# A change to a kernel

A Trainium2 kernel in raw Bass. Each change is traced through the code before it is run; then its result is given, and at the end why.

## The inputs

From the reference program:

~~~python
kernel_name = 'mk_decoder_preln_d1_seqx_r4_104d21'
~~~

The reference program's inputs, by name, type and shape:

~~~text
x: float32 [8, 512, 256]
ctx_1024: float32 [8, 512, 256]
mask_BxSxS2_ik1: int32 [8, 512, 512]
L0_attn_ln_g: float32 [256]
L0_attn_ln_b: float32 [256]
L0_attn_w_qkvb: float32 [256, 1024]
L0_attn_b_qkvb: float32 [1024]
L0_attn_w_out: float32 [256, 256]
L0_attn_b_out: float32 [256]
L0_xattn_gamma: float32 [256]
L0_xattn_beta: float32 [256]
L0_ffn_ln_g: float32 [256]
L0_ffn_ln_b: float32 [256]
L0_ffn_w1: float32 [1024, 256]
L0_ffn_w2: float32 [256, 1024]
~~~

## The kernel

This version passes the check below. Parts that the changes do not touch are left out, as marked.

~~~python
import math
from contextlib import ExitStack
import numpy as np
import concourse.bass as bass
from concourse import mybir
F32 = mybir.dt.float32
BF16 = mybir.dt.bfloat16
I32 = mybir.dt.int32
ALU = mybir.AluOpType
ACT = mybir.ActivationFunctionType
AX = mybir.AxisListType
P = 128
B, S, D = 8, 512, 256
NH, HD = 16, 16
NW = S // P
NT = B * NW
DC = D // P
FF = 1024
FC = FF // P
CH = 8
NCH = P // CH
HE = HD + 1
SEG = 128
LN_EPS = 1e-5
NORM_EPS = 1e-6
NEG = -9000000000000000.0
ROUND = 12582912.0
BITS = 31
def quantile_ranks(n):
    at = np.float32(1.0 - 0.005) * np.float32(n - 1)
    low, high = np.floor(at), np.ceil(at)
    weight = np.float32(at - low)
    return n - int(low), n - int(high), float(np.float32(1) - weight), float(weight)
class Chain:
    def __init__(self, engine, sem):
        self.engine, self.sem, self.k = engine, sem, 0
    def issue(self, instruction):
        self.k += 1
        instruction.then_inc(self.sem, 1)
        return self.k
    def need(self, place):
        self.engine.wait_ge(self.sem, place)
    def __call__(self, instruction):
        self.need(self.issue(instruction))
    def restart(self):
        self.engine.sem_clear(self.sem)
        self.k = 0
def decoder(nc, x, ctx, mask, ln_g, ln_b, w_qkvb, b_qkvb, w_out, b_out, x_gamma, x_beta,
# ... lines 49 to 53 left out
    def row(v):
        return v.rearrange("(a n) -> a n", a=1)
    def column(v):
        return v.rearrange("(c p) -> p c", p=P)
    def everywhere(v):
        return v.rearrange("(a n) -> a n", a=1).broadcast_to([P, v.shape[0]])
    with ExitStack() as stack:
        def sb(name, shape, dt=F32):
            return stack.enter_context(nc.sbuf_tensor(name, shape, dt))
        def sem(name):
            return stack.enter_context(nc.semaphore(name))
        xs = sb("xs", [P, NT, D])
        ident = sb("ident", [P, P])
        ident_b = sb("ident_b", [P, P], BF16)
        ones = sb("ones", [P, P])
# ... lines 69 to 82 left out
        nT = [sb(f"nT{k}", [P, DC, P]) for k in range(2)]
        ARENA = NT * FF
        arena = sb("arena", [P, ARENA])
        at = [0]
        def take(n):
            at[0] += n
            assert at[0] <= ARENA
            return arena[:, at[0] - n:at[0]]
        projn = take(3 * B * D).rearrange("p (s b n) -> p s b n", s=3, b=B)
# ... lines 92 to 101 left out
        un = take(P * HD)
        att = take(NH * P)
        sq_tmp = uscaled
        wraw = [arena[:, k * 2 * FF:(k + 1) * 2 * FF].rearrange("p (c n) -> p c n", c=(FC, DC)[k]) for k in range(2)]
        at[0] = 0
# ... lines 107 to 118 left out
        at[0] = 0
        g = take(NT * FF).rearrange("p (n f) -> p n f", n=NT)
        y = arena[:, ARENA - NT * D:ARENA].rearrange("p (n d) -> p n d", n=NT)
        WORK = 7744
        work = sb("work", [P, WORK])
        def take_work(n):
            at[0] += n
            assert at[0] <= WORK, at[0]
            return work[:, at[0] - n:at[0]]
        at[0] = 0
        wq_s = take_work(DC * 4 * D).rearrange("p (c n) -> p c n", c=DC)
        wo_s = take_work(DC * D).rearrange("p (c n) -> p c n", c=DC)
        bias_s = take_work(4 * D)
        qT = take_work(DC * 2 * P).rearrange("p (h e t) -> p h e t", h=DC, e=2)
        kT = take_work(DC * P).rearrange("p (h t) -> p h t", h=DC)
        kst = take_work(D)
        sblk = take_work(B * DC * P).rearrange("p (b h n) -> p b h n", b=B, h=DC)
        sraw = take_work(D)
        same_head = take_work(P)
        on = take_work(D)
        kk_c = [take_work(CH) for _ in range(2)]
        err = [take_work(HD) for _ in range(2)]
        dif = [take_work(HD) for _ in range(2)]
        probe, pool_probe = (take_work(1)[0:1, :] for _ in range(2))
        oT = take_work(D).rearrange("p (c n) -> p c n", c=DC)
# ... lines 144 to 147 left out
        at[0] = 0
# ... lines 149 to 152 left out
        hqT = [take_work(FF // 2).bitcast(BF16) for _ in range(2)]
        junk = take_work(NT * FF // SEG * 2).bitcast(mybir.dt.uint8)
        m8 = [take_work(8 * FC) for _ in range(2)]
        v_i = sb("v_i", [P, 1], I32)
        c_i = sb("c_i", [P, 1], I32)
        bit_i = sb("bit_i", [P, 1], I32)
        keep_i = sb("keep_i", [P, 1], I32)
        cnt = sb("cnt", [P, 1])
        acc = sb("acc", [P, 1])
        acc2 = sb("acc2", [P, 2])
        row2b = sb("row2b", [1, 2])
        flag2 = sb("flag2", [P, 2], I32)
        top2 = sb("top2", [P, 2])
        row2 = sb("row2", [1, 2])
        lowv = sb("lowv", [P, 1])
        amax = sb("amax", [P, 1])
        sq_s = sb("sq_s", [P, 2])
        deq = sb("deq", [P, 2])
        flag = sb("flag", [P, 2], I32)
        ps = [stack.enter_context(nc.psum_tensor(f"ps{k}", [P, 512], F32)) for k in range(4)]
        psT = [stack.enter_context(nc.psum_tensor(f"psT{k}", [P, 512], F32)) for k in range(2)]
        psX = stack.enter_context(nc.psum_tensor("psX", [P, 512], F32))
        psY = stack.enter_context(nc.psum_tensor("psY", [P, 512], F32))
        psO = [psX[:, 0:D], psY[:, 0:D]]
        turn_ps, sw_ps, qk_ps, o_ps = psT[0], psT[1], psY, psX
# ... lines 178 to 182 left out
         upd_out, up_ready, un_T, un_out, kn_copied) = [sem(n) for n in (
             "biases_ready xn_ready xn_T nT_ready nT_used proj_out head_T heads_out knorm_done staged chunk_done "
             "upd_out up_ready un_T un_out kn_copied").split()]
        (qk_out, kst_ready, s_mm, s_out, s_masked, s_added, att_mm, att_out, att_masked, o_mm, on_ready, on_T,
         oT_ready, xr_ready, w_mm, x_out) = [sem(n) for n in (
             "qk_out kst_ready s_mm s_out s_masked s_added att_mm att_out att_masked o_mm on_ready on_T "
             "oT_ready xr_ready w_mm x_out").split()]
        ctx_in = [sem(f"ctx_in{k}") for k in range(2)]
        (b_done, ctx_T, ctxT_ready, q_ready, q_T, qT_ready, logit_mm, logit_ready, prob_ready,
# ... lines 192 to 203 left out
        scale_ready = [sem(f"scale_ready{k}") for k in range(2)]
        C = 2
        block = stack.enter_context(nc.Block())
        def settle(engine, n=7):
            engine.wait_ge(consts, n)
        def flat(ap):
            return ap.rearrange("p a n -> p (a n)")
        @block.sync
        def _(sp):
            for w in range(NW):
                sp.dma_start(xs[:, w * B:(w + 1) * B, :], x_v[:, w]).then_inc(x_in, 16)
            sp.dma_start(wq_s, w_qkvb.rearrange("(c p) n -> p c n", p=P)).then_inc(w_in, 16)
            sp.dma_start(wo_s, w_out.rearrange("(c p) n -> p c n", p=P)).then_inc(w_in, 16)
            sp.dma_start(bias_s[0:1, 0:3 * D], row(b_qkvb)[:, D:4 * D]).then_inc(w_in, 16)
            sp.dma_start(bias_s[0:1, 3 * D:4 * D], row(b_out)).then_inc(w_in, 16)
            for c in range(DC):
                sp.dma_start(lng_s[:, c:c + 1], ln_g[c * P:(c + 1) * P].rearrange("(p a) -> p a", a=1)).then_inc(w_in, 16)
                sp.dma_start(lnb_s[:, c:c + 1], ln_b[c * P:(c + 1) * P].rearrange("(p a) -> p a", a=1)).then_inc(w_in, 16)
                sp.dma_start(qb_s[:, c:c + 1], b_qkvb[c * P:(c + 1) * P].rearrange("(p a) -> p a", a=1)).then_inc(w_in, 16)
                sp.dma_start(kb_s[:, c:c + 1], b_qkvb[D + c * P:D + (c + 1) * P].rearrange("(p a) -> p a", a=1)).then_inc(w_in, 16)
            sp.dma_start(wraw[0], w1.rearrange("(c p) n -> p c n", p=P)).then_inc(wraw_in, 16)
            sp.dma_start(wraw[1], w2.rearrange("(c p) n -> p c n", p=P)).then_inc(wraw_in, 16)
            sp.wait_ge(x_out, NT + C)
            for t, vec in ((xg_s, x_gamma), (xb_s, x_beta), (fg_s, f_g), (fb_s, f_b)):
                sp.dma_start(t[:, :], everywhere(vec)).then_inc(const_in, 16)
            with sp.Fori(0, B // 2) as bp:
                for k in range(2):
                    b = bp * 2 + k
                    sp.wait_ge(b_done, b - 1 + C)
                    sp.dma_start(ctx_s[k], ctx_v[:, bass.ds(b, 1)].rearrange("p a k d -> p (a k) d")).then_inc(ctx_in[k], 16)
                    sp.dma_start(mask_s[k], mask_v[:, bass.ds(b, 1)].rearrange("p a w t -> p (a w) t")).then_inc(ctx_in[k], 16)
            with sp.Fori(0, NW) as w:
                with sp.Fori(0, B) as b:
                    sp.wait_ge(out_ready, w * B + b + 1 + C)
                    sp.dma_start(out_v[:, bass.ds(w, 1), bass.ds(b, 1)].rearrange("p a c d -> p (a c) d"),
                                 xs[:, bass.ds(w * B + b, 1), :]).then_inc(stored, 16)
            sp.wait_ge(stored, 16 * NT)
        @block.gpsimd
        def _(pool):
            nc.gpsimd.memset(ident[:, :], 0.0).then_inc(pool_own, 1)
            nc.gpsimd.memset(ones[:, :], 1.0).then_inc(consts, 1)
            nc.gpsimd.memset(nstate, 0.0).then_inc(consts, 1)
            nc.gpsimd.memset(upd_c[1], 0.0).then_inc(consts, 1)
            nc.gpsimd.memset(hk[:, (2 * P - 1) * HD:], 0.0).then_inc(consts, 1)
            nc.gpsimd.memset(sblk.rearrange("p b h n -> p (b h n)"), 0.0).then_inc(consts, 1)
            nc.gpsimd.memset(same_head, 1.0).then_inc(pool_own, 1)
            pool.wait_ge(pool_own, 2)
            blocks = same_head.rearrange("p (h i) -> p h i", h=NH // DC)
            nc.gpsimd.affine_select(out=blocks, in_=blocks, compare_op=ALU.is_ge, fill=0.0, base=0,
                                    pattern=[[-HD, NH // DC], [0, HD]], channel_multiplier=1).then_inc(pool_own, 1)
            pool.wait_ge(pool_own, 3)
            nc.gpsimd.affine_select(out=blocks, in_=blocks, compare_op=ALU.is_ge, fill=0.0, base=HD - 1,
                                    pattern=[[HD, NH // DC], [0, HD]], channel_multiplier=-1).then_inc(pool_own, 1)
            nc.gpsimd.affine_select(out=ident[:, :], in_=ident[:, :], compare_op=ALU.not_equal, fill=1.0,
                                    base=0, pattern=[[-1, P]], channel_multiplier=1).then_inc(consts, 1)
            pool.wait_ge(consts, 6)
            nc.gpsimd.tensor_copy(ident_b[:, :], ident[:, :]).then_inc(consts, 1)
            pool.wait_ge(pool_own, 4)
            G = nc.gpsimd
            for s in (staged, upd_out, s_added):
# ... lines 264 to 266 left out
            def stage(p, c):
                G.tensor_copy(key_c[p], hk[:, bass.ds(c * (CH * HD), CH * HD)])
                G.tensor_copy(beta_c[p], hb[:, bass.ds(c * (CH * HD), CH * HD)])
                G.tensor_copy(kk_c[p], hg[:, bass.ds(c * CH, CH)])
                own(G.tensor_copy(prods[p][:, :, :, HD:HE].rearrange("p t i j -> p (t i j)"),
                                  hv[:, bass.ds(c * (CH * HD), CH * HD)]))
                pool.sem_inc(staged, 1)
            def after_chunk(w, cp, p, more):
                g = w * NCH + cp * 2 + p
                pool.wait_ge(chunk_done, g + 1)
                own(G.tensor_copy(hv[:, bass.ds((g % (2 * NCH)) * (CH * HD), CH * HD)], upd_c[p]))
                pool.sem_inc(upd_out, 1)
                if more:
                    stage(p, (g + 2) % (2 * NCH))
            def tile_masks(o):
                pool.wait_ge(att_out, 4 * o + 8)
                own(G.tensor_copy(pool_probe, same_head[0:1, 0:1]))
                heads = att.rearrange("p (h t) -> p h t", h=NH)
                G.affine_select(out=heads, in_=heads, compare_op=ALU.is_ge, fill=0.0, base=0,
                                pattern=[[0, NH], [1, P]], channel_multiplier=-1).then_inc(att_masked, 1)
                pool.wait_ge(s_out, o + 1)
                both = sraw.rearrange("p (h n) -> p h n", h=DC)
                own(G.tensor_tensor(both, both, same_head.rearrange("p (a n) -> p a n", a=1).broadcast_to([P, DC, P]),
                                    ALU.mult))
                b = bass.ds(o % B, 1)
                old = sblk[:, b].rearrange("p a h n -> p (a h) n")
                G.tensor_tensor(old, old, both, ALU.add).then_inc(s_added, 1)
            def window_done(w):
                pool.wait_ge(un_T, w * 4 + C)
                G.tensor_tensor(uscaled.rearrange("p (t i) -> p t i", i=HD), hv[:, bass.ds((w % 2) * (P * HD), P * HD)].rearrange("p (t i) -> p t i", i=HD),
                                hr[:, bass.ds((w % 2) * P, P)].rearrange("p (t i) -> p t i", i=1).broadcast_to([P, P, HD]),
                                ALU.mult).then_inc(up_ready, 1)
                pool.wait_ge(up_ready, w + 1)
            def window(w, masks, last):
                first = 0
# ... lines 302 to 328 left out
        def shared_lanes(q, par):
            kept = (hk, hv, hb)[q // 4][:, bass.ds(par * (P * HD), P * HD)]
            d = 4 * (q % 4)
            return kept.rearrange("p (t n) -> p t n", n=HD)[:, :, d:d + 4]
        @block.scalar
        def _(act):
            A = nc.scalar
            own = Chain(act, act_own)
            for s in (nT_ready, proj_out, qk_out, on_ready, x_out, qT_ready, prob_ready, probT_ready, hqT_ready,
                      gabs, gq_ready, gqT_ready):
                act.sem_inc(s, C)
            for q in range(8):
# ... lines 341 to 343 left out
                else:
                    dst = flat(w2t[:, 2 * (q - 4):2 * (q - 4) + 2, :])
                A.activation(dst, ps[q % 4][:, :], ACT.Copy).then_inc(tern_out, 1)
            def root(number, n):
                act.wait_ge(sqrt_in, number)
                A.activation(tmp[1][:, 0:n], tmp[0][:, 0:n], ACT.Sqrt).then_inc(roots, 1)
            root(1, NT)
            root(2, NT)
            act.wait_ge(w_in, 16 * 12)
            act.wait_ge(biases_ready, 1)
            act.sem_inc(att_out, 4)
            def norm_and_turn(i, q, k):
                act.wait_ge(xn_T, q - 1 + C)
                settle(act, 1)
                A.activation(xn[k][:, :], flat(xs[:, bass.ds(i, 1), :]), ACT.Identity,
                             bias=mean[:, bass.ds(i, 1)], scale=scale1[:, bass.ds(i, 1)]).then_inc(xn_ready, 1)
            def scaled_by_feature(q, k):
                act.wait_ge(xn_T, q + 1 + C)
                act.wait_ge(nT_used, q - 1 + C)
                for c in range(DC):
                    last = A.activation(nT[k][:, c, :], turn_ps[:, c * P:(c + 1) * P], ACT.Identity,
                                        bias=lnb_s[:, c:c + 1], scale=lng_s[:, c:c + 1])
                last.then_inc(nT_ready, 1)
            def project(w, q0):
                with act.Fori(0, B // 2) as bp:
                    for k in range(2):
                        i, q = w * B + bp * 2 + k, q0 + bp * 2 + k
                        norm_and_turn(i, q, k)
                        scaled_by_feature(q, k)
                        act.wait_ge(nT_used, q + 1 + C)
                        settle(act, 2)
                        b = bass.ds(bp * 2 + k, 1)
                        A.activation(projn[:, 0:2, b, :].rearrange("p s a n -> p s (a n)"),
                                     ps[2 * k][:, :].rearrange("p (s n) -> p s n", s=2), ACT.Copy)
                        A.activation(flat(projn[:, 2, b, :]), ps[2 * k + 1][:, 0:D], ACT.Sigmoid).then_inc(proj_out, 1)
            def heads(w):
                for q in range(12):
                    act.wait_ge(head_T, w * 12 + q + 1)
                    settle(act, 1 + q % 6)
                    A.activation(shared_lanes(q, w % 2), ps[q % 4][:, :].rearrange("p (d t) -> p t d", d=4),
                                 ACT.Copy).then_inc(heads_out, 1)
                act.wait_ge(sqrt_in, 2 + w + 1)
                A.activation(tmp[1][:, :], tmp[0][:, :], ACT.Sqrt).then_inc(roots, 1)
            def outputs(w, q0):
                for q in range(4):
                    act.wait_ge(un_T, w * 4 + q + 1 + C)
                    A.activation(un.rearrange("p (n d) -> p n d", d=HD)[:, :, 4 * q:4 * q + 4],
                                 ps[q][:, :].rearrange("p (d n) -> p n d", d=4), ACT.Copy).then_inc(un_out, 1)
                def queries_and_keys(o):
                    for hc in range(DC):
                        for e in range(2):
                            A.activation(qT[:, hc, e, :], qk_ps[:, hc * P:(hc + 1) * P], ACT.Identity,
                                         bias=qbias[:, hc, e:e + 1], scale=parity[:, e:e + 1])
                        last = A.activation(kT[:, hc, :], qk_ps[:, (DC + hc) * P:(DC + hc + 1) * P], ACT.Identity,
                                            bias=kb_s[:, hc:hc + 1])
                    last.then_inc(qk_out, 1)
                def tile(b, k, ahead=2):
                    o, q = w * B + b, q0 + b
                    for r in range(4):
                        act.wait_ge(att_mm, 4 * o + r + 1)
                        A.activation(att[:, r * 512:(r + 1) * 512], ps[r][:, :], ACT.Copy).then_inc(att_out, 1)
                    act.wait_ge(s_mm, o + C)
                    A.activation(kst, flat(kn[:, bass.ds(b, 1), :]), ACT.Copy).then_inc(kst_ready, 1)
                    if ahead > 0:
                        scaled_by_feature(q + 1, 1 - k)
                    A.activation(xn[k][:, :], flat(xs[:, bass.ds(o, 1), :]), ACT.Identity,
                                 bias=shift1[:, bass.ds(o, 1)], scale=rstd[:, bass.ds(o, 1)]).then_inc(xr_ready, 1)
                    if ahead > 0:
                        act.wait_ge(nT_used, q + 2 + C)
                        queries_and_keys(o + 1)
                    act.wait_ge(o_mm, o + 1)
                    A.activation(on, o_ps[:, 0:D], ACT.Copy).then_inc(on_ready, 1)
                    act.wait_ge(on_T, o + 1)
                    A.activation(flat(oT), turn_ps[:, 0:D], ACT.Copy).then_inc(oT_ready, 1)
                    if ahead > 1:
                        norm_and_turn(o + 2, q + 2, k)
                    act.wait_ge(s_mm, o + 1 + C)
                    act.wait_ge(s_added, o + C)
                    A.activation(sraw, o_ps[:, 0:D], ACT.Copy).then_inc(s_out, 1)
                    act.wait_ge(w_mm, o + 1)
                    own(A.activation(probe, sw_ps[0:1, 0:1], ACT.Copy))
                    A.activation(flat(xs[:, bass.ds(o, 1), :]), sw_ps[:, 0:D], ACT.Copy).then_inc(x_out, 1)
                norm_and_turn(w * B, q0, 0)
                scaled_by_feature(q0, 0)
                norm_and_turn(w * B + 1, q0 + 1, 1)
                act.wait_ge(nT_used, q0 + 1 + C)
                queries_and_keys(w * B)
                with act.Fori(0, B // 2 - 1) as bp:
                    own.restart()
                    for k in range(2):
                        tile(bp * 2 + k, k)
                own.restart()
                tile(B - 2, 0, ahead=1)
                tile(B - 1, 1, ahead=0)
            project(0, 0)
            heads(0)
            with act.Fori(1, NW) as w:
                own.restart()
                act.wait_ge(proj_out, w * B + C)
                settle(act, 1)
                own(A.activation(kn.rearrange("p b n -> p (b n)"), projn[:, 0].rearrange("p b n -> p (b n)"), ACT.Copy))
# ... lines 445 to 503 left out
        def _(v):
            V = nc.vector
# ... lines 506 to 508 left out
            def newton(dst, t, r, m, chain=own):
                chain(V.reciprocal(dst, r))
                chain(V.tensor_tensor(m, dst, dst, ALU.mult))
                chain(V.tensor_tensor(m, m, t, ALU.mult))
                chain(V.tensor_scalar(m, m, -0.5, 1.5, ALU.mult, ALU.add))
                chain(V.tensor_tensor(dst, dst, m, ALU.mult))
            T = [t[:, 0:NT] for t in tmp]
            def inv_sqrt(dst, var, number):
                V.tensor_scalar(T[0], var, LN_EPS, None, ALU.add).then_inc(sqrt_in, 1)
                v.wait_ge(roots, number)
                newton(dst, T[0], T[1], T[3])
            def tile_stats(src):
                with v.Fori(0, NT) as n:
                    own.restart()
                    own(V.bn_stats(flat(stats[:, bass.ds(n, 1), :]), flat(src[:, bass.ds(n, 1), :])))
                own.restart()
            def mean_var(mu, var, m):
                a, b = stats[:, :, 1], stats[:, :, 4]
                own(V.tensor_tensor(mu, a, b, ALU.add))
                own(V.tensor_scalar(mu, mu, 0.5, None, ALU.mult))
                own(V.tensor_tensor(m, a, b, ALU.subtract))
                own(V.tensor_tensor(m, m, m, ALU.mult))
                own(V.tensor_tensor(var, stats[:, :, 2], stats[:, :, 5], ALU.add))
                own(V.tensor_scalar(m, m, 0.25, None, ALU.mult))
                own(V.tensor_scalar(var, var, 1.0 / D, None, ALU.mult))
                own(V.tensor_tensor(var, var, m, ALU.add))
            def twice_normed(number):
                mean_var(mean[:, :], T[2], T[3])
                inv_sqrt(rstd[:, :], T[2], number)
                own(V.tensor_tensor(T[0], rstd[:, :], rstd[:, :], ALU.mult))
                own(V.tensor_tensor(T[2], T[0], T[2], ALU.mult))
                inv_sqrt(scale1[:, :], T[2], number + 1)
                own(V.tensor_tensor(scale1[:, :], scale1[:, :], rstd[:, :], ALU.mult))
            v.wait_ge(wraw_in, 32)
            for k in range(2):
                wr = wraw[k].rearrange("p c n -> p (c n)")
                own(V.tensor_reduce(wsum[:, k:k + 1], wr, AX.X, ALU.add, apply_absolute_value=True))
            v.wait_ge(consts, 7)
            V.tensor_copy(acc2[:, :], wsum[:, :]).then_inc(abs_ready, 1)
            v.wait_ge(abs_sum, 1)
            own(V.tensor_scalar(gam[:, :], psX[:, 0:2], 1.0 / (FF * D), 1e-5, ALU.mult, ALU.add))
# ... lines 550 to 561 left out
            own(V.tensor_tensor(mean[:, :], mean[:, :], scale1[:, :], ALU.mult))
            own(V.tensor_scalar(mean[:, :], mean[:, :], -1.0, None, ALU.mult))
            heads_of = ident[:, :].rearrange("p (h e d) -> p e h d", e=2, d=HD)
            v.wait_ge(w_in, 16 * 12)
            for e in range(2):
                own(V.tensor_reduce(parity[:, e:e + 1], heads_of[:, e], AX.XY, ALU.add))
                own(V.tensor_scalar(qbias[:, :, e], qb_s, parity[:, e:e + 1], None, ALU.mult))
            v.sem_inc(biases_ready, 1)
            def key_norms(w, wait_un=True):
                par = w % 2
                v.wait_ge(heads_out, 12 * (w + 1))
                if wait_un:
                    v.wait_ge(un_T, 4 * (w - 1) + C)
# ... lines 575 to 692 left out
            def candidates(ab, m, n, n_seg, chain):
                for s in range(n_seg - 1):
                    V.max(m[:, 8 * s:8 * s + 8], ab[:, s * SEG:(s + 1) * SEG])
                s = n_seg - 1
                chain(V.max(m[:, 8 * s:8 * s + 8], ab[:, s * SEG:(s + 1) * SEG]))
                chain(V.tensor_copy(cand[:, bass.ds(n * (8 * n_seg), 8 * n_seg)], m[:, 0:8 * n_seg]))
# ... lines 699 to 731 left out
            def across(part_s, whole_s, n, chain):
                V.tensor_copy(acc2[:, :], top2[:, :]).then_inc(part_s, 1)
                v.wait_ge(whole_s, n)
                chain(V.tensor_reduce(row2[:, :], psX[0:1, 0:2 * P].rearrange("p (a n) -> p a n", a=2), AX.X, ALU.max))
                V.tensor_copy(row2b[:, :], row2[:, :]).then_inc(part_s, 1)
                v.wait_ge(whole_s, n + 1)
            def low_value(chain):
                chain(V.tensor_copy(lowv[:, :], psX[:, 0:1]))
                chain(V.copy_predicated(lowv[:, :], keep_i[:, :], v_i[:, :].bitcast(F32)))
# ... lines 741 to 810 left out
            with v.Fori(0, NT // 2) as n2:
                own.restart()
                for k in range(2):
# ... lines 814 to 819 left out
                    xt = flat(xs[:, bass.ds(n, 1), :])
                    V.scalar_tensor_tensor(xt, psO[k], deq[:, 1:2], xt, ALU.mult, ALU.add).then_inc(out_ready, 1)
            own.restart()
        @block.tensor
        def _(pe):
            M = nc.tensor
            for s in (b_done, un_T, nT_used, s_mm, xn_T, q_T, logit_mm, prob_T, pv_ready, hq_T, up_mm, gq_T, down_mm):
                pe.sem_inc(s, C)
            pe.wait_ge(abs_ready, 1)
            pe.wait_ge(consts, 7)
            M.matmul(psX[:, 0:2], ones[:, :], acc2[:, :], start=True, stop=True).then_inc(abs_sum, 1)
            for q in range(8):
                pe.wait_ge(tern_ready, 1 + q // 4)
# ... lines 833 to 840 left out
                    last = M.transpose(ps[q % 4][:, r * P:(r + 1) * P], src, ident[:, :])
                last.then_inc(tern_T, 1)
            pe.wait_ge(tern_out, 8)
            pe.wait_ge(w_in, 16 * 12)
            def turn(q, k):
                pe.wait_ge(xn_ready, q + 1)
                pe.wait_ge(nT_ready, q + C)
                for c in range(DC):
                    last = M.transpose(turn_ps[:, c * P:(c + 1) * P], xn[k][:, c * P:(c + 1) * P], ident[:, :])
                last.then_inc(xn_T, 1)
            def project(w, q0, banks_free=None):
                with pe.Fori(0, B // 2) as bp:
                    for k in range(2):
                        i, q = w * B + bp * 2 + k, q0 + bp * 2 + k
                        turn(q, k)
                        pe.wait_ge(nT_ready, q + 1 + C)
                        pe.wait_ge(proj_out, i - 1 + C)
                        if banks_free:
                            banks_free()
                        for bank, first, n in ((ps[2 * k], 0, 2 * D), (ps[2 * k + 1], 2 * D, D)):
                            M.matmul(bank[:, 0:n], ones[0:1, :], bias_s[0:1, first:first + n], start=True, stop=False)
                            for c in range(DC):
                                last = M.matmul(bank[:, 0:n], nT[k][:, c, :], wq_s[:, c, D + first:D + first + n],
                                                start=False, stop=c == DC - 1)
                        last.then_inc(nT_used, 1)
            def heads(w):
                pe.wait_ge(proj_out, (w + 1) * B + C)
                for q in range(12):
                    if q >= 4:
                        pe.wait_ge(heads_out, w * 12 + q - 3)
                    for r in range(4):
                        lanes = projn[:, q // 4].rearrange("p b (h d) -> p d (b h)", d=HD)[:, 4 * (q % 4) + r]
                        last = M.transpose(ps[q % 4][:, r * P:(r + 1) * P], lanes, ident[:, :])
                    last.then_inc(head_T, 1)
            def outputs(w, q0, heads_before):
                pe.wait_ge(up_ready, w + 1)
                pe.wait_ge(heads_out, heads_before)
                for q in range(4):
                    for r in range(4):
# ... lines 880 to 882 left out
                def queries_and_keys(b, k):
                    o, q = w * B + b, q0 + b
                    turn(q, k)
                    pe.wait_ge(nT_ready, q + 1 + C)
                    pe.wait_ge(qk_out, o + C)
                    for m in range(2 * DC):
                        for c in range(DC):
                            last = M.matmul(qk_ps[:, m * P:(m + 1) * P], wq_s[:, c, m * P:(m + 1) * P], nT[k][:, c, :],
                                            start=c == 0, stop=c == DC - 1)
                    last.then_inc(nT_used, 1)
                def tile(b, k, more=True):
                    o = w * B + b
                    pe.wait_ge(qk_out, o + 1 + C)
                    for r in range(4):
                        pe.wait_ge(att_out, 4 * o + r + 1)
                        rows = slice(32 * r, 32 * r + 32)
                        for hc in range(DC):
                            last = M.matmul(ps[r][:, hc * 2 * P:(hc + 1) * 2 * P], kT[rows, hc, :],
                                            qT[rows, hc, :, :].rearrange("p e t -> p (e t)"), start=True, stop=True)
                        last.then_inc(att_mm, 1)
                    pe.wait_ge(s_out, o)
                    pe.wait_ge(s_added, o + C)
                    for hc in range(DC):
                        for e in range(2):
                            M.matmul(o_ps[:, hc * P:(hc + 1) * P], qT[:, hc, e, :], flat(sblk[:, bass.ds(b, 1), hc, :]),
                                     start=hc == 0 and e == 0, stop=False, skip_group_check=True)
                    if more:
                        queries_and_keys(b + 1, 1 - k)
                    pe.wait_ge(att_masked, o + 1)
                    pe.wait_ge(un_out, 4 * (w + 1))
                    for r in range(4):
                        for hc in range(DC):
                            for e in range(2):
                                head = (NH // DC) * hc + 2 * r + e
                                at_ = r * 512 + (2 * hc + e) * P
                                last = M.matmul(o_ps[:, head * HD:(head + 1) * HD], att[:, at_:at_ + P],
                                                un[:, bass.ds(b * D + head * HD, HD)], start=False, stop=True,
                                                skip_group_check=True)
                    last.then_inc(o_mm, 1)
                    pe.wait_ge(x_out, o + C)
                    pe.wait_ge(xr_ready, o + 1)
                    M.matmul(sw_ps[:, 0:D], ones[0:1, :], bias_s[0:1, 3 * D:4 * D], start=True, stop=False)
                    M.matmul(sw_ps[:, 0:D], ident[:, :], xn[k][:, :], start=False, stop=False)
                    pe.wait_ge(on_ready, o + 1 + C)
                    for c in range(DC):
                        last = M.transpose(turn_ps[:, c * P:(c + 1) * P], on[:, c * P:(c + 1) * P], ident[:, :])
                    last.then_inc(on_T, 1)
                    pe.wait_ge(kst_ready, o + 1)
                    for hc in range(DC):
                        last = M.matmul(o_ps[:, hc * P:(hc + 1) * P], kst[:, hc * P:(hc + 1) * P],
                                        un[:, bass.ds(b * D + hc * P, P)], start=True, stop=True)
                    last.then_inc(s_mm, 1)
                    pe.wait_ge(oT_ready, o + 1)
                    for c in range(DC):
                        last = M.matmul(sw_ps[:, 0:D], oT[:, c, :], wo_s[:, c, :], start=False, stop=c == DC - 1)
                    last.then_inc(w_mm, 1)
# ... lines 939 to 941 left out
                        tile(bp * 2 + k, k)
                tile(B - 2, 0)
                tile(B - 1, 1, more=False)
            project(0, 0)
            heads(0)
            with pe.Fori(1, NW) as w:
                def banks_free():
                    pe.wait_ge(heads_out, 12 * w)
                    pe.wait_ge(att_out, (w - 1) * (4 * B) + 4)
                project(w, w * (2 * B) - B, banks_free)
                heads(w)
                outputs(w - 1, w * (2 * B), 12 * (w + 1))
            outputs(NW - 1, NW * (2 * B) - B, 12 * NW)
            pe.wait_ge(x_out, NT + C)
            with pe.Fori(0, B // 2) as bp:
                for k in range(2):
                    b = bp * 2 + k
                    pe.wait_ge(ctx_in[k], (bp + 1) * 32)
                    pe.wait_ge(probT_ready, b * NW + C)
                    for c in range(DC):
                        for t in range(NW):
# ... lines 963 to 992 left out
            def combine(part_s, whole_s):
                with pe.Fori(0, BITS + 1) as r:
                    pe.wait_ge(part_s, r + 1)
                    M.matmul(psX[:, 0:1], ones[:, :], acc2[:, 0:1], start=True, stop=True).then_inc(whole_s, 1)
                pe.wait_ge(part_s, BITS + 2)
                for c in range(2):
                    last = M.transpose(psX[0:1, c * P:(c + 1) * P], acc2[:, c:c + 1], ident[:, :])
                last.then_inc(whole_s, 1)
                pe.wait_ge(part_s, BITS + 3)
                M.matmul(psX[:, 0:2], ones[0:1, :], row2b[0:1, :], start=True, stop=True).then_inc(whole_s, 1)
            def quantile(k):
                combine(part[k], whole[k])
                pe.wait_ge(part[k], BITS + 4)
                left_out = pe.value_load(flag2[0:1, k:k + 1])
                with pe.If(left_out > 0):
                    combine(slow_part[k], slow_whole[k])
# ... lines 1009 to 1040 left out
NAMES = ["x", "ctx_1024", "mask_BxSxS2_ik1", "L0_attn_ln_g", "L0_attn_ln_b", "L0_attn_w_qkvb",
         "L0_attn_b_qkvb", "L0_attn_w_out", "L0_attn_b_out", "L0_xattn_gamma", "L0_xattn_beta",
         "L0_ffn_ln_g", "L0_ffn_ln_b", "L0_ffn_w1", "L0_ffn_w2"]
def kernel(**inputs):
# ... lines 1045 to 1048 left out
    for name in NAMES:
        a = np.ascontiguousarray(inputs[name])
        arrays[f"in_{name}"] = a
        args.append(nc.dram_tensor(f"in_{name}", a.shape, mybir.dt.from_np(a.dtype), kind="ExternalInput").ap())
    out = nc.dram_tensor("out", (B, S, D), F32, kind="ExternalOutput").ap()
# ... lines 1054 to 1057 left out
~~~

## The check

Each version is built for the chip and then run in the instruction-level simulator with its race detector on. The run must end, and the outputs must be finite and agree with the reference within bounds. A version can fail by a data race, a semaphore race, a deadlock, NaN or inf, wrong values, a read of memory that it has not written, or a refusal by the build. The simulator fills memory that was never written with NaN and refuses most reads of bytes that still belong to an earlier tile.

## Change 1, to the kernel above

~~~diff
--- before.py
+++ after.py
@@ -128,14 +128,15 @@
         at[0] = 0
         wq_s = take_work(DC * 4 * D).rearrange("p (c n) -> p c n", c=DC)
         wo_s = take_work(DC * D).rearrange("p (c n) -> p c n", c=DC)
-        bias_s = take_work(4 * D)
+        bias_s = take_work(D)
         qT = take_work(DC * 2 * P).rearrange("p (h e t) -> p h e t", h=DC, e=2)
         kT = take_work(DC * P).rearrange("p (h t) -> p h t", h=DC)
         kst = take_work(D)
+        ust = take_work(2 * D).rearrange("p (e n) -> p e n", e=2)
+        sst = take_work(D).rearrange("p (h n) -> p h n", h=DC)
         sblk = take_work(B * DC * P).rearrange("p (b h n) -> p b h n", b=B, h=DC)
         sraw = take_work(D)
         same_head = take_work(P)
-        on = take_work(D)
         kk_c = [take_work(CH) for _ in range(2)]
         err = [take_work(HD) for _ in range(2)]
         dif = [take_work(HD) for _ in range(2)]
@@ -183,9 +184,9 @@
          upd_out, up_ready, un_T, un_out, kn_copied) = [sem(n) for n in (
              "biases_ready xn_ready xn_T nT_ready nT_used proj_out head_T heads_out knorm_done staged chunk_done "
              "upd_out up_ready un_T un_out kn_copied").split()]
-        (qk_out, kst_ready, s_mm, s_out, s_masked, s_added, att_mm, att_out, att_masked, o_mm, on_ready, on_T,
+        (qk_out, kst_ready, s_mm, s_out, s_masked, s_added, att_mm, att_out, att_masked, o_mm, ust_ready,
          oT_ready, xr_ready, w_mm, x_out) = [sem(n) for n in (
-             "qk_out kst_ready s_mm s_out s_masked s_added att_mm att_out att_masked o_mm on_ready on_T "
+             "qk_out kst_ready s_mm s_out s_masked s_added att_mm att_out att_masked o_mm ust_ready "
              "oT_ready xr_ready w_mm x_out").split()]
         ctx_in = [sem(f"ctx_in{k}") for k in range(2)]
         (b_done, ctx_T, ctxT_ready, q_ready, q_T, qT_ready, logit_mm, logit_ready, prob_ready,
@@ -204,7 +205,7 @@
         scale_ready = [sem(f"scale_ready{k}") for k in range(2)]
         C = 2
         block = stack.enter_context(nc.Block())
-        def settle(engine, n=7):
+        def settle(engine, n=8):
             engine.wait_ge(consts, n)
         def flat(ap):
             return ap.rearrange("p a n -> p (a n)")
@@ -214,8 +215,9 @@
                 sp.dma_start(xs[:, w * B:(w + 1) * B, :], x_v[:, w]).then_inc(x_in, 16)
             sp.dma_start(wq_s, w_qkvb.rearrange("(c p) n -> p c n", p=P)).then_inc(w_in, 16)
             sp.dma_start(wo_s, w_out.rearrange("(c p) n -> p c n", p=P)).then_inc(w_in, 16)
-            sp.dma_start(bias_s[0:1, 0:3 * D], row(b_qkvb)[:, D:4 * D]).then_inc(w_in, 16)
-            sp.dma_start(bias_s[0:1, 3 * D:4 * D], row(b_out)).then_inc(w_in, 16)
+            for r in range(3):
+                sp.dma_start(bias_s[32 * r:32 * r + 1, :], row(b_qkvb)[:, (r + 1) * D:(r + 2) * D]).then_inc(w_in, 16)
+            sp.dma_start(bias_s[96:97, :], row(b_out)).then_inc(w_in, 16)
             for c in range(DC):
                 sp.dma_start(lng_s[:, c:c + 1], ln_g[c * P:(c + 1) * P].rearrange("(p a) -> p a", a=1)).then_inc(w_in, 16)
                 sp.dma_start(lnb_s[:, c:c + 1], ln_b[c * P:(c + 1) * P].rearrange("(p a) -> p a", a=1)).then_inc(w_in, 16)
@@ -246,6 +248,7 @@
             nc.gpsimd.memset(upd_c[1], 0.0).then_inc(consts, 1)
             nc.gpsimd.memset(hk[:, (2 * P - 1) * HD:], 0.0).then_inc(consts, 1)
             nc.gpsimd.memset(sblk.rearrange("p b h n -> p (b h n)"), 0.0).then_inc(consts, 1)
+            nc.gpsimd.memset(ust.rearrange("p e n -> p (e n)"), 0.0).then_inc(consts, 1)
             nc.gpsimd.memset(same_head, 1.0).then_inc(pool_own, 1)
             pool.wait_ge(pool_own, 2)
             blocks = same_head.rearrange("p (h i) -> p h i", h=NH // DC)
@@ -256,7 +259,7 @@
                                     pattern=[[HD, NH // DC], [0, HD]], channel_multiplier=-1).then_inc(pool_own, 1)
             nc.gpsimd.affine_select(out=ident[:, :], in_=ident[:, :], compare_op=ALU.not_equal, fill=1.0,
                                     base=0, pattern=[[-1, P]], channel_multiplier=1).then_inc(consts, 1)
-            pool.wait_ge(consts, 6)
+            pool.wait_ge(consts, 7)
             nc.gpsimd.tensor_copy(ident_b[:, :], ident[:, :]).then_inc(consts, 1)
             pool.wait_ge(pool_own, 4)
             G = nc.gpsimd
@@ -280,7 +283,7 @@
                     stage(p, (g + 2) % (2 * NCH))
             def tile_masks(o):
                 pool.wait_ge(att_out, 4 * o + 8)
-                own(G.tensor_copy(pool_probe, same_head[0:1, 0:1]))
+                own(G.tensor_tensor(pool_probe, same_head[0:1, 0:1], same_head[0:1, 0:1], ALU.mult))
                 heads = att.rearrange("p (h t) -> p h t", h=NH)
                 G.affine_select(out=heads, in_=heads, compare_op=ALU.is_ge, fill=0.0, base=0,
                                 pattern=[[0, NH], [1, P]], channel_multiplier=-1).then_inc(att_masked, 1)
@@ -334,7 +337,7 @@
         def _(act):
             A = nc.scalar
             own = Chain(act, act_own)
-            for s in (nT_ready, proj_out, qk_out, on_ready, x_out, qT_ready, prob_ready, probT_ready, hqT_ready,
+            for s in (nT_ready, proj_out, qk_out, x_out, qT_ready, prob_ready, probT_ready, hqT_ready,
                       gabs, gq_ready, gqT_ready):
                 act.sem_inc(s, C)
             for q in range(8):
@@ -349,12 +352,11 @@
                 A.activation(tmp[1][:, 0:n], tmp[0][:, 0:n], ACT.Sqrt).then_inc(roots, 1)
             root(1, NT)
             root(2, NT)
-            act.wait_ge(w_in, 16 * 12)
+            act.wait_ge(w_in, 16 * 14)
             act.wait_ge(biases_ready, 1)
             act.sem_inc(att_out, 4)
             def norm_and_turn(i, q, k):
                 act.wait_ge(xn_T, q - 1 + C)
-                settle(act, 1)
                 A.activation(xn[k][:, :], flat(xs[:, bass.ds(i, 1), :]), ACT.Identity,
                              bias=mean[:, bass.ds(i, 1)], scale=scale1[:, bass.ds(i, 1)]).then_inc(xn_ready, 1)
             def scaled_by_feature(q, k):
@@ -365,23 +367,32 @@
                                         bias=lnb_s[:, c:c + 1], scale=lng_s[:, c:c + 1])
                 last.then_inc(nT_ready, 1)
             def project(w, q0):
-                with act.Fori(0, B // 2) as bp:
+                def tile(b, k, ahead=2):
+                    q = q0 + b
+                    if ahead > 0:
+                        scaled_by_feature(q + 1, 1 - k)
+                    act.wait_ge(nT_used, q + 1 + C)
+                    settle(act, 2 + k)
+                    b_ = bass.ds(b, 1)
+                    A.activation(projn[:, 0:2, b_, :].rearrange("p s a n -> p s (a n)"),
+                                 ps[2 * k][:, :].rearrange("p (s n) -> p s n", s=2), ACT.Copy)
+                    A.activation(flat(projn[:, 2, b_, :]), ps[2 * k + 1][:, 0:D], ACT.Copy).then_inc(proj_out, 1)
+                    if ahead > 1:
+                        norm_and_turn(w * B + b + 2, q + 2, k)
+                norm_and_turn(w * B, q0, 0)
+                norm_and_turn(w * B + 1, q0 + 1, 1)
+                scaled_by_feature(q0, 0)
+                with act.Fori(0, B // 2 - 1) as bp:
                     for k in range(2):
-                        i, q = w * B + bp * 2 + k, q0 + bp * 2 + k
-                        norm_and_turn(i, q, k)
-                        scaled_by_feature(q, k)
-                        act.wait_ge(nT_used, q + 1 + C)
-                        settle(act, 2)
-                        b = bass.ds(bp * 2 + k, 1)
-                        A.activation(projn[:, 0:2, b, :].rearrange("p s a n -> p s (a n)"),
-                                     ps[2 * k][:, :].rearrange("p (s n) -> p s n", s=2), ACT.Copy)
-                        A.activation(flat(projn[:, 2, b, :]), ps[2 * k + 1][:, 0:D], ACT.Sigmoid).then_inc(proj_out, 1)
+                        tile(bp * 2 + k, k)
+                tile(B - 2, 0, ahead=1)
+                tile(B - 1, 1, ahead=0)
             def heads(w):
                 for q in range(12):
                     act.wait_ge(head_T, w * 12 + q + 1)
                     settle(act, 1 + q % 6)
                     A.activation(shared_lanes(q, w % 2), ps[q % 4][:, :].rearrange("p (d t) -> p t d", d=4),
-                                 ACT.Copy).then_inc(heads_out, 1)
+                                 ACT.Copy if q < 8 else ACT.Sigmoid).then_inc(heads_out, 1)
                 act.wait_ge(sqrt_in, 2 + w + 1)
                 A.activation(tmp[1][:, :], tmp[0][:, :], ACT.Sqrt).then_inc(roots, 1)
             def outputs(w, q0):
@@ -397,6 +408,14 @@
                         last = A.activation(kT[:, hc, :], qk_ps[:, (DC + hc) * P:(DC + hc + 1) * P], ACT.Identity,
                                             bias=kb_s[:, hc:hc + 1])
                     last.then_inc(qk_out, 1)
+                def operands(b):
+                    act.wait_ge(un_out, 4 * (w + 1))
+                    for e in range(2):
+                        A.activation(ust[:, e, :].rearrange("p (h e d) -> p e h d", e=2, d=HD)[:, e],
+                                     un[:, bass.ds(b * D, D)].rearrange("p (h e d) -> p e h d", e=2, d=HD)[:, e], ACT.Copy)
+                    act.wait_ge(s_added, w * B + b - (B - 1) + C)
+                    A.activation(sst.rearrange("p h n -> p (h n)"), sblk[:, bass.ds(b, 1)].rearrange("p a h n -> p (a h n)"),
+                                 ACT.Copy).then_inc(ust_ready, 1)
                 def tile(b, k, ahead=2):
                     o, q = w * B + b, q0 + b
                     for r in range(4):
@@ -412,20 +431,21 @@
                         act.wait_ge(nT_used, q + 2 + C)
                         queries_and_keys(o + 1)
                     act.wait_ge(o_mm, o + 1)
-                    A.activation(on, o_ps[:, 0:D], ACT.Copy).then_inc(on_ready, 1)
-                    act.wait_ge(on_T, o + 1)
-                    A.activation(flat(oT), turn_ps[:, 0:D], ACT.Copy).then_inc(oT_ready, 1)
+                    A.activation(flat(oT), o_ps[:, 0:D], ACT.Copy).then_inc(oT_ready, 1)
+                    act.wait_ge(s_mm, o + 1 + C)
+                    act.wait_ge(s_added, o + C)
+                    A.activation(sraw, turn_ps[:, 0:D], ACT.Copy).then_inc(s_out, 1)
+                    if ahead > 0:
+                        operands(b + 1)
                     if ahead > 1:
                         norm_and_turn(o + 2, q + 2, k)
-                    act.wait_ge(s_mm, o + 1 + C)
-                    act.wait_ge(s_added, o + C)
-                    A.activation(sraw, o_ps[:, 0:D], ACT.Copy).then_inc(s_out, 1)
                     act.wait_ge(w_mm, o + 1)
                     own(A.activation(probe, sw_ps[0:1, 0:1], ACT.Copy))
                     A.activation(flat(xs[:, bass.ds(o, 1), :]), sw_ps[:, 0:D], ACT.Copy).then_inc(x_out, 1)
                 norm_and_turn(w * B, q0, 0)
+                norm_and_turn(w * B + 1, q0 + 1, 1)
                 scaled_by_feature(q0, 0)
-                norm_and_turn(w * B + 1, q0 + 1, 1)
+                operands(0)
                 act.wait_ge(nT_used, q0 + 1 + C)
                 queries_and_keys(w * B)
                 with act.Fori(0, B // 2 - 1) as bp:
@@ -543,7 +563,7 @@
             for k in range(2):
                 wr = wraw[k].rearrange("p c n -> p (c n)")
                 own(V.tensor_reduce(wsum[:, k:k + 1], wr, AX.X, ALU.add, apply_absolute_value=True))
-            v.wait_ge(consts, 7)
+            v.wait_ge(consts, 8)
             V.tensor_copy(acc2[:, :], wsum[:, :]).then_inc(abs_ready, 1)
             v.wait_ge(abs_sum, 1)
             own(V.tensor_scalar(gam[:, :], psX[:, 0:2], 1.0 / (FF * D), 1e-5, ALU.mult, ALU.add))
@@ -562,7 +582,7 @@
             own(V.tensor_tensor(mean[:, :], mean[:, :], scale1[:, :], ALU.mult))
             own(V.tensor_scalar(mean[:, :], mean[:, :], -1.0, None, ALU.mult))
             heads_of = ident[:, :].rearrange("p (h e d) -> p e h d", e=2, d=HD)
-            v.wait_ge(w_in, 16 * 12)
+            v.wait_ge(w_in, 16 * 14)
             for e in range(2):
                 own(V.tensor_reduce(parity[:, e:e + 1], heads_of[:, e], AX.XY, ALU.add))
                 own(V.tensor_scalar(qbias[:, :, e], qb_s, parity[:, e:e + 1], None, ALU.mult))
@@ -826,7 +846,7 @@
             for s in (b_done, un_T, nT_used, s_mm, xn_T, q_T, logit_mm, prob_T, pv_ready, hq_T, up_mm, gq_T, down_mm):
                 pe.sem_inc(s, C)
             pe.wait_ge(abs_ready, 1)
-            pe.wait_ge(consts, 7)
+            pe.wait_ge(consts, 8)
             M.matmul(psX[:, 0:2], ones[:, :], acc2[:, :], start=True, stop=True).then_inc(abs_sum, 1)
             for q in range(8):
                 pe.wait_ge(tern_ready, 1 + q // 4)
@@ -841,7 +861,7 @@
                     last = M.transpose(ps[q % 4][:, r * P:(r + 1) * P], src, ident[:, :])
                 last.then_inc(tern_T, 1)
             pe.wait_ge(tern_out, 8)
-            pe.wait_ge(w_in, 16 * 12)
+            pe.wait_ge(w_in, 16 * 14)
             def turn(q, k):
                 pe.wait_ge(xn_ready, q + 1)
                 pe.wait_ge(nT_ready, q + C)
@@ -849,20 +869,27 @@
                     last = M.transpose(turn_ps[:, c * P:(c + 1) * P], xn[k][:, c * P:(c + 1) * P], ident[:, :])
                 last.then_inc(xn_T, 1)
             def project(w, q0, banks_free=None):
-                with pe.Fori(0, B // 2) as bp:
+                def tile(b, k, more=True):
+                    i, q = w * B + b, q0 + b
+                    if more:
+                        turn(q + 1, 1 - k)
+                    pe.wait_ge(nT_ready, q + 1 + C)
+                    pe.wait_ge(proj_out, i - 1 + C)
+                    if banks_free:
+                        banks_free()
+                    for s, bank, first in ((0, ps[2 * k], 0), (1, ps[2 * k], D), (2, ps[2 * k + 1], 0)):
+                        M.matmul(bank[:, first:first + D], ones[32 * s:32 * s + 1, :], bias_s[32 * s:32 * s + 1, :],
+                                 start=True, stop=False)
+                        for c in range(DC):
+                            last = M.matmul(bank[:, first:first + D], nT[k][:, c, :], wq_s[:, c, (s + 1) * D:(s + 2) * D],
+                                            start=False, stop=c == DC - 1)
+                    last.then_inc(nT_used, 1)
+                turn(q0, 0)
+                with pe.Fori(0, B // 2 - 1) as bp:
                     for k in range(2):
-                        i, q = w * B + bp * 2 + k, q0 + bp * 2 + k
-                        turn(q, k)
-                        pe.wait_ge(nT_ready, q + 1 + C)
-                        pe.wait_ge(proj_out, i - 1 + C)
-                        if banks_free:
-                            banks_free()
-                        for bank, first, n in ((ps[2 * k], 0, 2 * D), (ps[2 * k + 1], 2 * D, D)):
-                            M.matmul(bank[:, 0:n], ones[0:1, :], bias_s[0:1, first:first + n], start=True, stop=False)
-                            for c in range(DC):
-                                last = M.matmul(bank[:, 0:n], nT[k][:, c, :], wq_s[:, c, D + first:D + first + n],
-                                                start=False, stop=c == DC - 1)
-                        last.then_inc(nT_used, 1)
+                        tile(bp * 2 + k, k)
+                tile(B - 2, 0)
+                tile(B - 1, 1, more=False)
             def heads(w):
                 pe.wait_ge(proj_out, (w + 1) * B + C)
                 for q in range(12):
@@ -900,12 +927,13 @@
                             last = M.matmul(ps[r][:, hc * 2 * P:(hc + 1) * 2 * P], kT[rows, hc, :],
                                             qT[rows, hc, :, :].rearrange("p e t -> p (e t)"), start=True, stop=True)
                         last.then_inc(att_mm, 1)
-                    pe.wait_ge(s_out, o)
-                    pe.wait_ge(s_added, o + C)
+                    pe.wait_ge(oT_ready, o)
+                    pe.wait_ge(ust_ready, o + 1)
                     for hc in range(DC):
                         for e in range(2):
-                            M.matmul(o_ps[:, hc * P:(hc + 1) * P], qT[:, hc, e, :], flat(sblk[:, bass.ds(b, 1), hc, :]),
+                            M.matmul(o_ps[:, hc * P:(hc + 1) * P], sst[:, hc, :], qT[:, hc, e, :],
                                      start=hc == 0 and e == 0, stop=False, skip_group_check=True)
+                    pe.wait_ge(s_out, o)
                     if more:
                         queries_and_keys(b + 1, 1 - k)
                     pe.wait_ge(att_masked, o + 1)
@@ -913,23 +941,18 @@
                     for r in range(4):
                         for hc in range(DC):
                             for e in range(2):
-                                head = (NH // DC) * hc + 2 * r + e
                                 at_ = r * 512 + (2 * hc + e) * P
-                                last = M.matmul(o_ps[:, head * HD:(head + 1) * HD], att[:, at_:at_ + P],
-                                                un[:, bass.ds(b * D + head * HD, HD)], start=False, stop=True,
-                                                skip_group_check=True)
+                                cols = slice(hc * P + 32 * r, hc * P + 32 * r + 32)
+                                last = M.matmul(o_ps[32 * r:32 * r + 32, hc * P:(hc + 1) * P], ust[:, e, cols],
+                                                att[:, at_:at_ + P], start=False, stop=True, skip_group_check=True)
                     last.then_inc(o_mm, 1)
                     pe.wait_ge(x_out, o + C)
+                    M.matmul(sw_ps[:, 0:D], ones[96:97, :], bias_s[96:97, :], start=True, stop=False)
                     pe.wait_ge(xr_ready, o + 1)
-                    M.matmul(sw_ps[:, 0:D], ones[0:1, :], bias_s[0:1, 3 * D:4 * D], start=True, stop=False)
                     M.matmul(sw_ps[:, 0:D], ident[:, :], xn[k][:, :], start=False, stop=False)
-                    pe.wait_ge(on_ready, o + 1 + C)
-                    for c in range(DC):
-                        last = M.transpose(turn_ps[:, c * P:(c + 1) * P], on[:, c * P:(c + 1) * P], ident[:, :])
-                    last.then_inc(on_T, 1)
                     pe.wait_ge(kst_ready, o + 1)
                     for hc in range(DC):
-                        last = M.matmul(o_ps[:, hc * P:(hc + 1) * P], kst[:, hc * P:(hc + 1) * P],
+                        last = M.matmul(turn_ps[:, hc * P:(hc + 1) * P], kst[:, hc * P:(hc + 1) * P],
                                         un[:, bass.ds(b * D + hc * P, P)], start=True, stop=True)
                     last.then_inc(s_mm, 1)
                     pe.wait_ge(oT_ready, o + 1)
@@ -942,6 +965,7 @@
                         tile(bp * 2 + k, k)
                 tile(B - 2, 0)
                 tile(B - 1, 1, more=False)
+                pe.wait_ge(s_out, (w + 1) * B)
             project(0, 0)
             heads(0)
             with pe.Fori(1, NW) as w:
~~~

### Trace

1. Hunks in order.
- `work`: `bias_s` shrinks to D columns; `ust` (2D) and `sst` (D) are added; `on` is removed.
- Semaphores: `on_ready` and `on_T` go, `ust_ready` is added; the default of `settle` becomes 8.
- SP: four bias DMAs to partitions 0, 32, 64, 96.
- Pool: a memset of `ust` on `consts`; the wait becomes 7; the probe becomes a `tensor_tensor`.
- ACT: `w_in` wait 16*14; `settle` leaves `norm_and_turn`; `project` is pipelined; Sigmoid moves to `heads`; `operands` is new; `oT` comes from `o_ps`, `sraw` from `turn_ps`; the prologue is reordered.
- DVE and PE: constants 8 and 16*14.
- PE: `project` is pipelined, with bias matmuls from partition 32*s; `o_ps` is computed transposed; the `sw_ps` bias comes from partition 96; state matmuls go to `turn_ps`; a final `s_out` wait.

2. Space and counts. `work` changes by -768 +512 +256 -256 = -256 elements, so the assert holds. `w_in`: 2 weights + 4 biases + 8 columns = 14 DMAs, matching 16*14. `consts`: ones, nstate, upd_c, hk, sblk, ust, ident = 7, then ident_b = 8. The `ust` zeros are written before `v.wait_ge(consts, 8)`, which precedes `biases_ready`, which ACT waits for.

3. Pipelined `project`, w=0, q0=0. `xn_T`, `nT_ready` and `nT_used` start at 2.
- ACT issues norm(0) and norm(1), so `xn_ready`=2.
- PE turn(0) gives `xn_T`=3. ACT scaled(0) gives `nT_ready`=3.
- PE tile 0: turn(1) needs `nT_ready`>=3, so `turn_ps` has been read; `xn_T`=4.
- ACT scaled(1) writes `nT[1]`. PE's matmuls give `nT_used`=3, and ACT copies banks 0 and 1.
- norm(2) waits `xn_T`>=3, so turn(0) has read `xn[0]`. scaled(2) waits `nT_used`>=3 before overwriting `nT[0]`.
- PE tile 2 waits `proj_out`>=3 before reusing `ps[0]`.
Each semaphore still gains 8 per call, so q0 arithmetic holds; tile 7 skips the turn on both engines. No cycle arises.

4. Bias matmuls in `project`. Groups s=0 and s=1 share bank `ps[2k]`, one after the other. The second `start=True` clears bits only, after group 0 has stopped, and the data stays. Do different row tiles write one bank at once? The Trainium skill, PSUM page, says different row tiles may not access one bank at the same time. The s=1 bias (rows from 32) follows a 128-row matmul that occupies those same rows of the array, so the two are not disjoint row tiles. The s=2 bias targets the other bank. Start partitions 0, 32, 64 and 96 are all tile positions according to the Trainium skill, TensorE page, and `ones` and `bias_s` start on the same partition each time.

5. Sigmoid. It is elementwise, and q 8 to 11 are `projn[:, 2]` (q // 4 = 2), so applying it after the transpose gives the same `hb`. Other readers of `projn[:, 2]` would lie in left-out lines; the printed ones read only `projn[:, 0]`.

6. `operands`, values. `ust[:, e]` receives the columns of heads with parity e and keeps zeros elsewhere. With `cols` = hc*128+32r..+32, output partition 32r+j sums `ust[s,e,col]*att[s,t]`; only the 16 columns of head 8hc+2r+e are non-zero, matching `at_`. The state term `sst[:,hc].T @ qT[:,hc,e]` gives [n,t], the transpose of the old product. So `o_ps` holds `oT` directly. Bits: the first matmul clears the bank on all quadrants, hc=1 e=0 overwrites, and the rest add.

7. `operands`, ordering.
- `un`: `act.wait_ge(un_out, 4 * (w + 1))` covers ACT's own writes.
- `sblk[b]`: last written by tile o-8, whose increment brings `s_added` to o-7+C, exactly the wait. For w=0, b=0 the value is -5; the passing code never goes below 0 in the printed lines, and whether a negative value is accepted is not shown.
- Overwriting `ust` and `sst`: operands(b+1) follows `act.wait_ge(o_mm, o + 1)`, and matmuls complete in order.
- Pool's add into `sblk[b]` for tile o follows `s_out`>=o+1, incremented by a later ACT instruction than the `sst` copy; PE also waited `ust_ready` o+1 before `s_mm`, which precedes `s_out`. That chain closes it.
- The two `ust` copies carry no increment; the following `sst` copy does, on an in-order queue.

8. `o_ps` (psX). PE tile o starts after `oT_ready`>=o, the read of tile o-1. ACT's read waits `o_mm`. Rewriting `oT` at tile o: its reader, `w_mm` o, was waited for at the end of ACT tile o-1. Closed both ways.

9. `turn_ps`, now shared by turns and state matmuls. The state matmul of tile o follows turn(q+1) and `pe.wait_ge(nT_ready, q + 1 + C)` inside `queries_and_keys(b + 1)`, so scaled(q+1) has read the bank. It also follows `s_out`>=o. For tile 7, with no turn, scaled(q0+7) was waited for in tile 6. The next turn waits `s_out`>=o+1 at the next tile, and the next `project` or later phase waits `(w + 1) * B`. The last `project` turn is read before `nT_ready` lets the first output turn run.

10. Deadlock in `outputs`, w=0, q0=8.
- ACT: norm, norm, scaled(8) after PE turn(8), operands(0) (`ust_ready`=1), then `nT_used`>=11 and queries.
- PE tile 0: scores, `ust_ready`>=1, `s_out`>=0, turn(9) needs `xn_ready`>=10 (prologue) and `nT_ready`>=11.
- ACT tile 0: four `att` copies, `kst`, scaled(9), `xr_ready`, queries(1), then `o_mm`, which needs only Pool's mask.
- PE: `sw_ps`, state matmul, `s_mm`=3. ACT: `oT`, `sraw`, `s_out`=1, operands(1), norm(10).
- PE tile 1 needs `qk_out`, `oT_ready`>=1, `ust_ready`>=2, `s_out`>=1 and `xn_ready`>=11, all issued before ACT's `w_mm` wait, which PE has already met.
- operands(b+1) at w=1, b=7 needs `s_added`>=10, from window 0.
PE's prologue of `outputs` is left out.

11. `xn[k]`. norm(o+2) overwrites the residual that the `ident` matmul read. Previously `on_T` ordered this; now `act.wait_ge(s_mm, o + 1 + C)` does, since the state matmul follows the `ident` matmul on PE. The residual write after turn(q) is covered by earlier `xn_T` waits. In the prologue, norm into `xn[1]` waits `xn_T`>=q0+C, after the last `project` turn. At the next `project`, `xn[1]` was last read in tile 7, behind `w_mm`.

12. Small items. The `sw_ps` bias matmul still follows `x_out`>=o+C. The removed `settle(act, 1)` waited on a count long reached; `mean` and `scale1` precede `biases_ready`. The pool probe reads `same_head` and writes only `pool_probe`. Later phases that reuse `work` start after `x_out` reaches NT+C; the smaller layout shifts which buffers they overlap, and those lines are left out.

13. Weighing. No certain fault appears in the printed lines. Open points are the negative wait value of step 7, matmul operands at partition 96, and the shifted overlap in `work`. The riskiest new access is the state matmul into `turn_ps`, closed by `pe.wait_ge(nT_ready, q + 1 + C)`, `pe.wait_ge(s_out, o)` and `pe.wait_ge(s_out, (w + 1) * B)`. The version is expected to pass.

Verdict before the run: it passes the check (chance of passing: 62 in 100).

### Result

The version failed with a data race.

~~~text
PsumBankConflict: PSUM bank conflict (core 0): PE WRITE(ps0) and the earlier PE WRITE(ps0) both use PSUM bank 0, partitions 0-31, and nothing orders them: the earlier instruction is PE instruction #38 and engine PE is only synchronized with PE instructions through #35. PSUM collision: two Tensor Engine matmuls from different row tiles (stationary operands at SBUF partitions 0 and 32, tiling mode 32x128) write the same PSUM bank quadrant (partitions 0-127 and 0-127) without ordering. The PE array runs different row tiles of one tiling mode concurrently; on trn2 this is NRT error 1004 (PSUM_COLLISION) at 4 or more fp32 columns per matmul and silently wrong sums at 1-2 columns.
Prior Instruction I-4830 :  PE Matmult wait:S[proj_out]>=R[PE_tmp_4827] out=[dt.float32@ps0_set:[[512, 128], [1, 256]]] in=[dt.float32@work_set+2560:[[7744, 1], [1, 256]], dt.float32@ones_set:[[128, 1], [1, 128]]] start_tensor_calc=True stop_tensor_calc=False tile_size=(32, 128) tile_position=(0, 0) 
Current Instruction I-4833 :  PE Matmult out=[dt.float32@ps0_set+256:[[512, 128], [1, 256]]] in=[dt.float32@work_set+250368:[[7744, 1], [1, 256]], dt.float32@ones_set+4096:[[128, 1], [1, 128]]] start_tensor_calc=True stop_tensor_calc=False tile_size=(32, 128) tile_position=(32, 0) 
~~~

## Trying a fix

Step 4 raised this hazard and wrongly dismissed it. The earlier write, I-4830, is the s=0 bias at partition 0, columns 0 to 255 of ps0; I-4833 is the s=1 bias at partition 32, columns from 256. For the race detector, the 128-row matmuls between them supply no ordering.

~~~diff
--- before.py
+++ after.py
@@ -129,13 +129,13 @@
         wq_s = take_work(DC * 4 * D).rearrange("p (c n) -> p c n", c=DC)
         wo_s = take_work(DC * D).rearrange("p (c n) -> p c n", c=DC)
-        bias_s = take_work(D)
+        bias_s = take_work(2 * D)
         qT = take_work(DC * 2 * P).rearrange("p (h e t) -> p h e t", h=DC, e=2)
         kT = take_work(DC * P).rearrange("p (h t) -> p h t", h=DC)
         kst = take_work(D)
         ust = take_work(2 * D).rearrange("p (e n) -> p e n", e=2)
-        sst = take_work(D).rearrange("p (h n) -> p h n", h=DC)
         sblk = take_work(B * DC * P).rearrange("p (b h n) -> p b h n", b=B, h=DC)
         sraw = take_work(D)
         same_head = take_work(P)
+        sst = take_work(D).rearrange("p (h n) -> p h n", h=DC)
         kk_c = [take_work(CH) for _ in range(2)]
         err = [take_work(HD) for _ in range(2)]
@@ -217,6 +217,7 @@
             sp.dma_start(wo_s, w_out.rearrange("(c p) n -> p c n", p=P)).then_inc(w_in, 16)
             for r in range(3):
-                sp.dma_start(bias_s[32 * r:32 * r + 1, :], row(b_qkvb)[:, (r + 1) * D:(r + 2) * D]).then_inc(w_in, 16)
-            sp.dma_start(bias_s[96:97, :], row(b_out)).then_inc(w_in, 16)
+                sp.dma_start(bias_s[64 * (r // 2):64 * (r // 2) + 1, (r % 2) * D:(r % 2 + 1) * D],
+                             row(b_qkvb)[:, (r + 1) * D:(r + 2) * D]).then_inc(w_in, 16)
+            sp.dma_start(bias_s[96:97, 0:D], row(b_out)).then_inc(w_in, 16)
             for c in range(DC):
                 sp.dma_start(lng_s[:, c:c + 1], ln_g[c * P:(c + 1) * P].rearrange("(p a) -> p a", a=1)).then_inc(w_in, 16)
@@ -879,5 +880,6 @@
                         banks_free()
                     for s, bank, first in ((0, ps[2 * k], 0), (1, ps[2 * k], D), (2, ps[2 * k + 1], 0)):
-                        M.matmul(bank[:, first:first + D], ones[32 * s:32 * s + 1, :], bias_s[32 * s:32 * s + 1, :],
+                        part = 64 * (s // 2)
+                        M.matmul(bank[:, first:first + D], ones[part:part + 1, :], bias_s[part:part + 1, first:first + D],
                                  start=True, stop=False)
                         for c in range(DC):
@@ -948,5 +950,5 @@
                     last.then_inc(o_mm, 1)
                     pe.wait_ge(x_out, o + C)
-                    M.matmul(sw_ps[:, 0:D], ones[96:97, :], bias_s[96:97, :], start=True, stop=False)
+                    M.matmul(sw_ps[:, 0:D], ones[96:97, :], bias_s[96:97, 0:D], start=True, stop=False)
                     pe.wait_ge(xr_ready, o + 1)
                     M.matmul(sw_ps[:, 0:D], ident[:, :], xn[k][:, :], start=False, stop=False)
~~~

Both biases of ps[2 * k] now use the row tile at partition 0; the third stays at 64 in its own bank, and proj_out separates reuses. The DMA count stays 14. Widening adds 256 elements, back to the original total; sst takes the place of on, so sblk and everything after it sit at their original offsets. The negative s_added wait and the rest of outputs, which the failure may have hidden, remain the main risk. Chance of passing: 77 in 100.

The patched version stopped with an error in the simulator.

~~~text
ValueError: sem-ge-reg wait on semaphore #135 (s_added) compares with register Activation_tmp_1662 = -5, which the hardware reads as unsigned 4294967291. A wait value must be between 0 and 2147483647.
~~~

### A second try, on top of the first

The first fault no longer shows: the run stops at a fault that the race had hidden. The message names s_added, wait #135, with register value -5. Only the added wait in operands gives that: w * B + b - (B - 1) + C at w=0, b=0 is 0 + 0 - 7 + 2 = -5, read as unsigned 4294967291. Step 7 computed it and left it open. A repair must keep every value non-negative and still cover the last add into sblk[b], made by tile o-8. Waiting for w * B + b - 1 + C starts at 1 and covers more. It cannot block: for operands(b+1), tile o has already waited for s_added at o + C, the same value; for operands(0) in a later window, tile B - 1 waited for w * B - 1 + C. Pool's initial C meets the first. The other waits that the change added start at 0 or above.

~~~diff
--- before.py
+++ after.py
@@ -415,5 +415,5 @@
                         A.activation(ust[:, e, :].rearrange("p (h e d) -> p e h d", e=2, d=HD)[:, e],
                                      un[:, bass.ds(b * D, D)].rearrange("p (h e d) -> p e h d", e=2, d=HD)[:, e], ACT.Copy)
-                    act.wait_ge(s_added, w * B + b - (B - 1) + C)
+                    act.wait_ge(s_added, w * B + b - 1 + C)
                     A.activation(sst.rearrange("p h n -> p (h n)"), sblk[:, bass.ds(b, 1)].rearrange("p a h n -> p (a h n)"),
                                  ACT.Copy).then_inc(ust_ready, 1)
~~~

The wait now takes 1 at its first use and otherwise repeats a count that ACT has already waited for, so it adds no cycle and covers every earlier add into the block. No space or total changes. What remains is the part of outputs after this point, not yet reached: the transposed o_ps product, the state matmul in turn_ps and the lines left out. The trace of those orders holds in the printed code. Chance of passing: 82 in 100.

The patched version passed the check.

The run confirms both patches together; the patched version was not run on a chip. The race is cured: the two bias groups of `ps[2 * k]` share one row tile. The number 135 in the second message is the semaphore's, not a wait's. The new `s_added` wait never goes negative. At its first use it takes 1; after that it repeats counts that ACT has already waited for, so it adds no order there. Pool's initial increment, which meets the first use, stands in left-out lines. Given up is part of the narrowing: `bias_s` takes 2·D columns instead of D. The move of `sst` was not tested alone.

## Why change 1 failed

The rule that decides the race is from the Trainium skill, PSUM page: different row tiles of one tiling mode may not write one bank × quadrant at once, and software must synchronize two such writes; here the message reports the pair even in disjoint columns. The original kernel issued both bias matmuls of `project` from `ones[0:1, :]`, each into its own bank.

The second fault has its own rule, given by the tool's message: a wait value held in a register must not be negative, because the hardware reads it as unsigned. A count that has long been reached does not excuse a negative value. Before the change PE waited for `s_added` at `o + C`, which starts at 2.

On a chip, different row tiles whose writes to one bank × quadrant overlap in time raise error 1004 at 4 or more fp32 columns per matmul. Whether the two full-height matmuls keep this pair apart was not run on a chip.

The trace in hindsight. Step 4 went wrong. It asked the right question and cited the right rule, then closed with: "The s=1 bias (rows from 32) follows a 128-row matmul that occupies those same rows of the array, so the two are not disjoint row tiles."

That compares the s=1 bias only with its direct neighbour. The pair to compare was the two bias matmuls, three instructions apart. The step took the `nT[k]` matmuls between them for a barrier, but the printed loop has no `wait_ge` between s=0 and s=1 and no `then_inc` on s=0.

Step 7 did the arithmetic of the second fault rightly and left its meaning open: "whether a negative value is accepted is not shown". The second run showed that it is not. The order that this wait was meant to give was already there, since ACT waits for `s_added` at `o + C` in every tile. Asking what the wait added would have removed the open point.

Step 13 listed the negative wait but left out the bias pair, and still expected a pass. Of its other two open points, the operands at partition 96 passed in the patched version. The shifted overlap of change 1 was not tested as such: its run stopped in `project`, and the first patch changed the layout again, putting `kk_c` and everything after it back at the original offsets.

The counts in steps 2, 3 and 7 recount correctly. Step 10 starts from a wrong value: PE calls `outputs(w - 1, w * (2 * B), 12 * (w + 1))` with w=1, so window 0 has q0=16, not 8, and every count there that is built on q0 is 8 too low (turn(16), `nT_used`>=19, `xn_ready`>=18, `nT_ready`>=19). Its `s_added`>=10 belongs to operands(7), issued in tile 6, since tile 7 has `ahead=0`. Neither slip bears on the faults.

To carry over. When a change moves short-K matmul operands to other start partitions, list for each PSUM bank every matmul of that tile size with its row position, adjacent or not. Two different row positions of one tile size that write one bank × quadrant need a wait or an explicit drain between them, separate banks, or one common row position, as in the patch. Also evaluate each new wait value at the first iteration: a negative one is a fault, not a wait already met.
